# A change to a kernel

A Trainium2 kernel in raw Bass. Each change is traced through the code before it is run; then its result is given, and at the end why.

## The inputs

From the reference program:

~~~python
kernel_name = 'mk_gnn_preln_d4_gnn_r8_69f7ee'
~~~

The reference program's inputs, by name, type and shape:

~~~text
x: float32 [12500, 64]
src: int32 [200000]
dst: int32 [200000]
edge_attr_16: float32 [200000, 16]
edge_type_8: int32 [200000]
edge_weight: float32 [200000]
edge_weight1: float32 [200000, 1]
node_type_4: int32 [12500]
L0_gnn_Wk: float32 [4, 64, 64]
L0_gnn_Wq: float32 [4, 64, 64]
L0_gnn_Wv: float32 [4, 64, 64]
L0_gnn_Wa: float32 [4, 64, 64]
L0_gnn_rel_att: float32 [4, 8, 16, 16]
L0_gnn_rel_msg: float32 [4, 8, 16, 16]
L0_gnn_rel_pri: float32 [4, 8]
L1_gnn_Wa: float32 [64, 64]
L1_gnn_att_w: float32 [128, 1]
L1_gnn_Wg: float32 [64, 64]
L1_gnn_gate_w: float32 [192, 1]
L2_gnn_coeff: float32 [64, 4]
L3_gnn_W1: float32 [144, 64]
L3_gnn_b1: float32 [64]
L3_gnn_W2: float32 [144, 64]
L3_gnn_b2: float32 [64]
L3_gnn_W3: float32 [144, 64]
L3_gnn_b3: float32 [64]
~~~

## The kernel

This version passes the check below. Parts that the changes do not touch are left out, as marked.

~~~python
from contextlib import ExitStack
import numpy as np
import concourse.bass as bass
from concourse import mybir
ALU = mybir.AluOpType
ACT = mybir.ActivationFunctionType
AX = mybir.AxisListType.X
F32 = mybir.dt.float32
BF16 = mybir.dt.bfloat16
# ... lines 10 to 15 stand in the diff
D = 64
H = 4
HS = D // H
NT = 4
ET = 8
# ... lines 21 to 28 left out
C = 23
NC = J // C
assert NC * C == J
EP = P * J
# ... lines 33 to 36 left out
GRP = 14
# ... lines 38 to 41 left out
HOT = GROUPS * P // 2
# ... lines 43 to 45 left out
RING = 28
# ... lines 47 to 52 left out
ROUND = float(3 * 2 ** 22)
R0 = D + 2 * H
R1 = D + 3 + D
R3 = D + ED
G1 = 2 * D + 2
K17 = D + ED + 1
# ... lines 59 to 64 stand in the diff
PART = 1569
PARTS = 8
assert PART * PARTS > P * T and 2 * (SEGS + 1) <= 512
def wait(eng, sem, value):
    if isinstance(value, int) and value <= 0:
        return
    eng.wait_ge(sem, value)
    if not isinstance(value, int) and eng is CARRIER.get("sync"):
        eng.sem_inc(CARRIER["passed"], 1)
CARRIER = {}
def loop(eng, count, body):
    body(0)
    with eng.Fori(1, count) as i:
# ... lines 78 to 81 left out
def sl(i, scale, offset, size):
    start = i * scale + offset
    return slice(start, start + size) if isinstance(start, int) else bass.ds(start, size)
class Gnn:
    pass
def bc(ap, shape):
    return ap.to_broadcast(shape)
def alloc(nc, ctx):
    g = Gnn()
    def sb(name, shape, dt=F32):
        return ctx.enter_context(nc.sbuf_tensor(name, shape, dt))
    def dram(name, shape, dt=F32):
        return nc.dram_tensor(name, shape, dt, kind="Internal").ap()
    g.X = sb("X", [P, T, D])
    g.H = sb("Hn", [P, T, D])
    g.keep = sb("keep", [P, J])
    g.pen = sb("pen", [P, J])
# ... lines 99 to 104 stand in the diff
    g.end_i = sb("end_i", [P, T], I32)
    g.deg = sb("deg", [P, T])
    g.onehot_type = sb("types", [P, T, NT])
    g.ident = sb("ident", [P, P])
    g.allT = sb("allT", [P, P])
    g.penT = sb("penT", [P, P])
    g.iota = sb("iota", [P, P])
    g.iota_b = sb("iota_b", [P, P], BF16)
    g.Wkv = sb("Wkv", [P, 2, P])
    g.Wq = sb("Wq", [P, 2, D])
    g.Wout = sb("Wout", [P, NT * D])
    g.Wrel = sb("Wrel", [P, ET, P])
    g.W1 = sb("W1", [P, 132])
    g.w2row = sb("w2row", [P, D])
    g.a2row = sb("a2row", [P, D])
    g.spread_poly = sb("spread_poly", [P, GRP * D])
    g.Wz = sb("Wz", [P, 3, D])
    g.Wt = sb("Wt", [P, 3, D])
    g.E17 = sb("E17", [P, T, ED + 1])
    g.small = sb("small", [P, 8, T])
    g.arena = sb("arena", [P, ARENA])
# ... lines 126 to 130 left out
    g.end_tab = dram("end_tab", [NP, 1], I32)
    g.dst_tab = dram("dst_tab", [P * SEGS, SEG], I32)
# ... lines 133 to 136 left out
    g.tab0 = dram("tab0", [NP * ET, 2 * D])
    g.tab1 = dram("tab1", [NP, G1])
    g.tab3 = dram("tab3", [NP, D])
# ... lines 140 to 148 left out
def pool_sem(g, name):
    return g.new_pool_sem(name)
# ... lines 151 to 158 left out
def view(g, at, *shape, dt=F32):
    n = int(np.prod(shape))
# ... lines 161 to 169 left out
    if len(shape) == 2:
        ap = ap.rearrange("p (a b) -> p a b", b=shape[1])
    if len(shape) == 3:
        ap = ap.rearrange("p (a b c) -> p a b c", b=shape[1], c=shape[2])
    return ap, end
def kept_dst(g):
    return view(g, ARENA - JP, JP, dt=I32)[0]
def rows_of(flat, first, last):
    return flat[first * J:last * J].rearrange("(p j) -> p j", j=J)
NORM_OPS = 8
def norm_buffers(g, at):
    xs, at = view(g, at, GRP, D)
    mean, at = view(g, at, GRP)
    var, at = view(g, at, GRP)
    return (xs, mean, var), at
def norm_cols(nc, dve, g, i, bufs, s_n, s_root):
    v = nc.vector
    xs, mean, var = bufs
    cols, full = sl(i, GRP, 0, GRP), [P, GRP, D]
# ... lines 189 to 193 left out
    v.tensor_tensor(g.H[:, cols, :], g.X[:, cols, :], mean.unsqueeze(2).to_broadcast(full), ALU.subtract)\
# ... lines 195 to 204 left out
    v.scalar_tensor_tensor(out=g.H[:, cols, :], in0=g.H[:, cols, :], scalar=0.0,
                           in1=var.unsqueeze(2).to_broadcast(full), op0=ALU.max, op1=ALU.mult).then_inc(s_n, 1)
def norm_root(nc, act, i, bufs, s_n, s_root):
    act.wait_ge(s_n, i * NORM_OPS + 6)
# ... lines 209 to 214 stand in the diff
        "const", "dst_stored", "search_prepared", "differences", "row_steps", "row_samples", "less", "samples_taken", "segments"))
    s_att, s_attT, s_rel, s_wrel, s_late, s_lv, s_all = map(sem, (
        "att_turned", "att_copied", "att_multiplied", "relations", "late_products", "late_copied", "flags"))
    s_n, s_root, s_hm, s_tr, s_ht, s_kv, s_kvc, s_q, s_tab, s_tca, s_qdone = map(sem, (
        "norm", "root", "masked", "turned", "turned_copied", "kv", "kv_copied", "q_copied", "tab", "tab_copied", "q_stored"))
    s_start, s_look, s_d, s_one = map(sem, ("starts", "ends_stored", "d", "types"))
    s_win = pool_sem(g, "windows")
    s_lkd = pool_sem(g, "looked")
    s_scat = pool_sem(g, "scattered")
# ... lines 224 to 234 left out
    EARLY = 2 * GROUP
# ... lines 236 to 240 left out
    at = 0
    q, at = view(g, at, T, D)
    sq = q
    hm, at = view(g, at, GROUP, NT * D)
    ht, kv, tb = ([None] * 2 for _ in range(3))
    tb[0], at = view(g, at, 2, ET, 2 * D)
    ht[0], at = view(g, at, 4 * P)
    for b in range(2):
        kv[b], at = view(g, at, 2 * P)
    zeros, at = view(g, at, J)
    prev, at = view(g, at, 1, dt=I32)
    ty, at = view(g, at, T, dt=I32)
    tyf, at = view(g, at, T)
    ht[1], _ = view(g, at, 4 * P)
    att, at = view(g, at, ET, D)
    pri, at = view(g, at, ET)
    waT, at = view(g, at, 2 * D)
    vecs, at = view(g, at, 8)
    a2cols, at = view(g, at, P)
    steps_at = at
    steps, at = view(g, at, PART * PARTS, dt=BF16)
    attT, _ = view(g, at, ET, D)
    iota_i, at = view(g, at, PART, dt=I32)
    iota_h, at = view(g, at, PART, dt=F16)
# ... lines 265 to 267 left out
    begin_i, at = view(g, at, PARTS, dt=I32)
    begin, at = view(g, at, PARTS)
    heads, at = view(g, at, 1)
    limits, at = view(g, at, PARTS)
    bits, at = view(g, at, SEGS, dt=I32)
    samp, at = view(g, at, 2, S1, dt=BF16)
    delta, at = view(g, at, 2, S1, dt=BF16)
    dm, at = view(g, at, P)
    dm_b, at = view(g, at, P, dt=BF16)
    node_i, at = view(g, at, T1, dt=I32)
    node, at = view(g, at, T1)
    row, at = view(g, at, T1)
    inner_seg, at = view(g, at, T1)
    seg_i, at = view(g, at, T1, dt=I32)
    position, at = view(g, at, T1)
    part_i, at = view(g, at, 1, dt=I32)
    part, at = view(g, at, 1)
    look, at = view(g, at, 1, dt=I32)
    f, at = view(g, at, 8)
# ... lines 287 to 289 left out
    window, over = view(g, steps_at, T1, SEG, dt=I32)
    window_l, over = view(g, over, T1, SEG, dt=BF16)
# ... lines 292 to 297 stand in the diff
    blanks = g.q_start[0:EP, :].rearrange("(p j) f -> p (j f)", p=P).rearrange("p (b w) -> p b w", w=J)
    last = slice(P - 1, P)
    with ExitStack() as inner:
        bank = lambda n: inner.enter_context(nc.psum_tensor("fp_" + n, [P, 512], F32))
        ps_t = bank("turn")
        ps_k = [bank(f"kv{b}") for b in range(2)]
# ... lines 304 to 310 left out
        def _(sp):
            def load(out, in_, signal, slow=False):
                sp.dma_start(out, in_, allow_slow_non_contiguous=slow).then_inc(signal, 16)
            def edges_in(buf, flat, signal):
                load(buf[0:EVEN, :], rows_of(flat, 0, EVEN), signal)
                load(buf[EVEN:P - 1, :], rows_of(flat, EVEN, P - 1), signal)
                load(buf[last, 0:LAST], flat[(P - 1) * J:E].rearrange("(a j) -> a j", a=1), signal)
# ... lines 318 to 329 left out
            for buf, flat in ((src, a["src"]), (idx8, a["edge_type_8"]),
                              (g.pre[:, :], a["edge_weight1"].rearrange("e one -> (e one)"))):
                edges_in(buf, flat, s_ein)
            sp.wait_ge(s_pad, 5)
            sp.dma_start(g.s_start[0:EP, :].rearrange("(p j) a -> p (j a)", p=P), zeros).then_inc(s_zero, 16)
            for rows, width in ((g.rows0, R0), (g.rows1, R1), (g.rows3, R3), (g.rows3b, D)):
                sp.dma_start(rows[EP:EP + P, :], zeros[:, 0:width]).then_inc(s_zero, 16)
                sp.dma_start(rows[EP + P:EP + P + 1, :], zeros[0:1, 0:width]).then_inc(s_zero, 16)
            def blank(piece):
                sp.dma_start(blanks[:, piece, :], zeros.unsqueeze(1).to_broadcast([P, 2, J])).then_inc(s_zero, 16)
            for n in range(0, AHEAD, 2):
                blank(slice(n, n + 2))
# ... lines 342 to 404 left out
        def _(act):
            def load(out, in_, signal=s_w, slow=False):
                act.dma_start(out, in_, allow_slow_non_contiguous=slow).then_inc(signal, 16)
# ... lines 408 to 439 left out
            def copy_kv(i, y):
# ... lines 441 to 443 left out
                nc.scalar.copy(kv[b], ps_k[b][:, 0:2 * P]).then_inc(s_kvc, 1)
# ... lines 445 to 473 left out
        def _(pe):
# ... lines 475 to 479 left out
            for n, ts in enumerate(RUNS):
                wait(pe, s_less, n - 1)
                for slot, t in enumerate(ts):
                    rows = steps[:, t:t + (P - 1) * T + 1:T]
# ... lines 484 to 504 left out
            def project(i, y):
# ... lines 506 to 509 left out
                for z in range(2):
                    for k in range(2):
                        of = (2 * z + k) * P
                        nc.tensor.matmul(ps_k[b][:, z * P:z * P + P], g.Wkv[:, k, :], ht[b][:, of:of + P],
                                         start=(k == 0), stop=(k == 1))
                for z in range(2):
                    for k in range(2):
                        of = (2 * z + k) * P
# ... lines 518 to 557 left out
        def _(dve):
# ... lines 559 to 601 left out
            for n, ts in enumerate(RUNS):
# ... lines 603 to 606 left out
                v.tensor_tensor(less[n % 2][:, 0:k, :], samples[n % 2][:, 0:k, 0:SEGS],
                                node[:, ts[0]:ts[-1] + 1].unsqueeze(2).to_broadcast([P, k, SEGS]), ALU.is_lt).then_inc(s_less, 1)
# ... lines 609 to 619 left out
            v.tensor_scalar(row, row, float(J), None, ALU.mult).then_inc(s_d, 1)
# ... lines 621 to 625 left out
            def norm_mean(n, ts):
                full = [P, ts.stop - ts.start, D]
# ... lines 628 to 630 left out
                v.tensor_tensor(g.H[:, ts, :], g.X[:, ts, :], mean[:, ts].unsqueeze(2).to_broadcast(full), ALU.subtract)\
# ... lines 632 to 639 left out
            def norm_end(n, ts):
                full = [P, ts.stop - ts.start, D]
# ... lines 642 to 644 left out
                v.scalar_tensor_tensor(out=g.H[:, ts, :], in0=g.H[:, ts, :], scalar=0.0,
                                       in1=rstd[:, ts].unsqueeze(2).to_broadcast(full), op0=ALU.max, op1=ALU.mult)\
                 .then_inc(s_n, 1)
                dve.wait_ge(s_n, NORM_OPS * n + 8)
            def body(i, n):
                wait(dve, s_tr, i * PER)
                v.tensor_tensor(hm[:, 0:n, :].rearrange("p a (k f) -> p a k f", k=NT),
                                g.H[:, sl(i, GROUP, 0, n), :].unsqueeze(2).to_broadcast([P, n, NT, D]),
                                g.onehot_type[:, sl(i, GROUP, 0, n), :].unsqueeze(3).to_broadcast([P, n, NT, D]),
# ... lines 654 to 656 left out
            early, rest = slice(0, EARLY), slice(EARLY, T)
            norm_sum(0, early)
            norm_mean(0, early)
            dve.wait_ge(s_att, 1)
            v.tensor_copy(attT[0:D, :, :], ps_att[0:D, :, :]).then_inc(s_attT, 1)
            norm_var(0, early)
            dve.wait_ge(s_one, 1)
            for k in range(NT):
                ins = v.tensor_scalar(g.onehot_type[:, :, k], tyf, float(k), None, ALU.is_equal)
            ins.then_inc(s_one, 1)
            norm_end(0, early)
# ... lines 668 to 670 left out
            for t in range(ET):
                ins = v.tensor_scalar(g.Wrel[0:D, t, 0:D], ps_rel[0:D, t, :], pri[0:D, t:t + 1], float(HS) ** -0.5,
# ... lines 673 to 677 left out
            norm_var(1, rest)
            norm_end(1, rest)
            body(2, GROUP)
# ... lines 681 to 693 stand in the diff
            v.tensor_tensor(window_l, window, node.unsqueeze(2).to_broadcast([P, T1, SEG]), ALU.is_lt).then_inc(s_d, 1)
            dve.wait_ge(s_d, 5)
            v.tensor_reduce(inner_seg, window_l, AX, ALU.add).then_inc(s_d, 1)
# ... lines 697 to 700 left out
            v.tensor_scalar(node, node, float(EP), None, ALU.add)
# ... lines 702 to 711 left out
            v.tensor_scalar(g.end_i[:, :], ends, float(EP), None, ALU.add).then_inc(s_start, 1)
# ... lines 713 to 717 left out
            v.tensor_scalar(f[:, 1:2], part, float(J), float(J), ALU.mult, ALU.add)
# ... lines 719 to 734 left out
            v.tensor_scalar(g.penT[:, :], g.allT[:, :], 1.0, BIG, ALU.subtract, ALU.mult)
            dve.wait_ge(s_late, 2)
# ... lines 737 to 747 stand in the diff
                .then_inc(s_gath[b], 16)
def store_rows(eng, i, b, rows, width, out, s_rows, s_stored):
    wait(eng, s_rows, i * 2 + (b + 1))
    dest = rows[0:EP, :].rearrange("(p j) f -> p j f", p=P)[:, sl(i, 2 * C, b * C, C), 0:width]
    eng.dma_start(dest, out[b]).then_inc(s_stored[b], 16)
def to_psum(nc, act, copies, s_flags):
    for to, of in copies:
        ins = nc.scalar.copy(to, of)
    ins.then_inc(s_flags, 1)
def attention_edges_phase(nc, ctx, g):
    sem = lambda n: new_sem(nc, ctx, "ae_" + n)
    s_init, s_qt, s_qe, s_prod, s_score, s_max, s_diff, s_args, s_exp, s_half, s_second, s_wtd, s_rows = map(sem, (
# ... lines 760 to 771 stand in the diff
    qt, at = view(g, at, D, C1)
    mix, at = view(g, at, D, C1)
    a_, at = view(g, at, C, H)
    args_flat, at = view(g, at, 2 * C1 * H)
    args = args_flat.rearrange("p (a b h) -> p a b h", a=2, h=H)
    wts, at = view(g, at, C, H)
    ends, at = view(g, at, 2, 2 * H)
    q_rows = g.q_start[0:EP, :].rearrange("(p j) f -> p j f", p=P)
    dest = g.rows0[0:EP, :].rearrange("(p j) f -> p j f", p=P)
    HH = H // 2
    with nc.psum_tensor("ae_keep", [P, HF * C1], F32) as keep, nc.psum_tensor("ae_work", [P, HF * C1], F32) as work, \
# ... lines 783 to 786 left out
        @block.gpsimd
        def _(pool):
# ... lines 789 to 800 stand in the diff
            wait(sp, s_copied, NC)
            sp.dma_start(dest[:, (NC - 1) * C:NC * C, 0:R0], out).then_inc(s_st, 16)
            wait(sp, s_st, 16 * NC)
        @block.scalar
        def _(act):
            def take(c):
                cols = slice(c * C, c * C + C)
                wait(act, s_prod, 2 * c)
                nc.scalar.copy(keeps[:, :, 1:C1], g.keep[:, cols].unsqueeze(1).to_broadcast([P, HF, C])).then_inc(s_flags, 1)
                act.wait_ge(s_qin, 16 * (c + 1))
                nc.scalar.copy(qt[:, :, 1:C1], qin.rearrange("p j f -> p f j")).then_inc(s_qt, 1)
            def decays(h0):
                return nc.scalar.activation(works.rearrange("p (h d) j -> p h d j", h=HH),
                                            args[:, 0, :, h0:h0 + HH].rearrange("p j h -> p h j").unsqueeze(2)
# ... lines 815 to 817 left out
            for c in range(NC):
# ... lines 819 to 826 left out
                act.wait_ge(s_rows, c + 1)
# ... lines 828 to 830 left out
        def _(dve):
# ... lines 832 to 841 left out
            v.memset(mix[:, :, 0], 0.0).then_inc(s_init, 1)
            dve.wait_ge(s_init, 3)
# ... lines 844 to 850 stand in the diff
                dve.wait_ge(s_qt, c + 1)
                for x in range(2):
                    n = 2 * c + x + 1
                    fs = slice(x * HF, x * HF + HF)
                    wait(dve, s_prod, n - 1)
                    wait(dve, s_qc, n - 1)
# ... lines 857 to 863 stand in the diff
                     .then_inc(s_prod, 1)
                dve.wait_ge(s_prod, 2 * c + 2)
                v.tensor_reduce(a_, kv[:, :, 0:D].rearrange("p j (h d) -> p j h d", h=H), AX, ALU.add)\
# ... lines 867 to 876 left out
                v.tensor_tensor(args[:, 0, 1:C1], g.pen[:, cols].unsqueeze(2).to_broadcast([P, C, H]),
# ... lines 878 to 886 left out
                v.tensor_tensor(mix[:, :, 1:C1].rearrange("p (h d) j -> p j h d", h=H),
                                kv[:, :, D:2 * D].rearrange("p j (h d) -> p j h d", h=H),
                                prob.unsqueeze(3).to_broadcast([P, C, H, HS]), ALU.mult).then_inc(s_wtd, 1)
                dve.wait_ge(s_den, c + 1)
                dve.wait_ge(s_wtd, c + 1)
                for x in range(2):
# ... lines 893 to 901 left out
                    ins.then_inc(s_rows if x else s_half, 1)
                dve.wait_ge(s_rows, c + 1)
    return out
def carry_phase(nc, ctx, g, tag, rows, width, last, soft, peak=None):
    sem = lambda n: new_sem(nc, ctx, tag + "_" + n)
    s_v, s_pe, s_a, s_put = map(sem, ("v", "pe", "a", "put"))
    s_row = pool_sem(g, "fixed_rows")
    at = ARENA - 13 * (P + 2)
    bufs = []
    for _ in range(11):
        x, at = view(g, at, P + 1)
        bufs.append(x)
    rep, carry_m, carry_s, decay, own, own_s, back_m, back_s, top, row_rep, peak_carry = bufs
    row, _ = view(g, ARENA - 13 * (P + 2) - 140, width)
    with nc.psum_tensor(tag + "_t", [P, 512], F32) as ps, nc.psum_tensor(tag + "_b", [P, 512], F32) as pb, \
# ... lines 917 to 920 left out
        def _(pool):
# ... lines 922 to 925 left out
            pool.indirect_dma_start(out=rows, out_offset=fix, in_=row, in_offset=None).then_inc(s_row, 16)
# ... lines 927 to 1005 left out
def attention_end_phase(nc, ctx, g, agg):
    sem = lambda n: new_sem(nc, ctx, "ao_" + n)
# ... lines 1008 to 1010 left out
    s_hmm, s_rows, s_gate, s_tabd = map(sem, ("h_multiplied", "table_rows", "gate", "tabd"))
    s_tab = [sem(f"tab{b}") for b in range(2)]
    s_end = [pool_sem(g, f"ends{n}") for n in range(GROUPS)]
    g.s_scattered = pool_sem(g, "scattered")
    W = 132
    HALF = GRP // 2
    at = T * R0
    sel, at = view(g, at, GRP, NT * D)
    ht, rows, msg = ([None] * 2 for _ in range(3))
    for b in range(2):
        ht[b], at = view(g, at, 4, P)
        rows[b], at = view(g, at, GRP, W)
        msg[b], at = view(g, at, GRP, D)
    den, at = view(g, at, GRP, H)
    upd, at = view(g, at, GRP, D)
    dots, at = view(g, at, GRP, D)
    norm, at = norm_buffers(g, at)
# ... lines 1028 to 1036 left out
    with ExitStack() as inner:
# ... lines 1038 to 1056 left out
        def _(sp):
            for i in range(GROUPS):
                wait(sp, s_rows, len(THREES) * (i + 1))
# ... lines 1060 to 1067 left out
        def _(dve):
            v = nc.vector
            def take(i):
# ... lines 1071 to 1073 left out
                v.tensor_scalar(den, agg[:, cols, D:D + H], 1e-30, None, ALU.max).then_inc(s_v, 1)
                dve.wait_ge(s_v, i * 2 + 1)
                v.reciprocal(den, den).then_inc(s_v, 1)
# ... lines 1077 to 1079 left out
                v.tensor_tensor(msg[i % 2].rearrange("p t (h d) -> p t h d", h=H),
                                agg[:, cols, 0:D].rearrange("p t (h d) -> p t h d", h=H),
                                den.unsqueeze(3).to_broadcast([P, GRP, H, HS]), ALU.mult).then_inc(s_msg, 1)
# ... lines 1083 to 1107 left out
            def keep_gate(i):
                dve.wait_ge(s_rows, len(THREES) * (i + 1))
                v.tensor_copy(g.small[:, 7, i * GRP:i * GRP + GRP], rows[i % 2][:, :, 131]).then_inc(s_gate, 1)
# ... lines 1111 to 1120 left out
        def _(act):
# ... lines 1122 to 1135 left out
            def rows_of_group(i):
                turned_rows(i, 0)
                for w, ys in enumerate(THREES):
# ... lines 1139 to 1147 left out
                    ins.then_inc(s_rows, 1)
# ... lines 1149 to 1155 left out
        def _(pe):
# ... lines 1157 to 1161 left out
            def out_of_group(i):
# ... lines 1163 to 1166 left out
                for u, ys in enumerate(FOURS):
                    n = turn_of_message(i, u)
                    pe.wait_ge(s_ht, n + 1)
                    for y in ys:
                        z, slot = y // 2, y % 2
                        if slot == 0:
                            wait(pe, s_sel, i * len(TWOS) + z - 1)
                        for b in range(2):
                            r = slice(b * D, b * D + D)
                            ins = nc.tensor.matmul(ps_o[b][z % 2][:, slot * NT * D:(slot + 1) * NT * D],
# ... lines 1177 to 1179 left out
            def rows_of_group(i):
# ... lines 1181 to 1183 left out
                for w, ys in enumerate(THREES):
# ... lines 1185 to 1188 left out
                    wait(pe, s_rows, i * len(THREES) + w)
                    for slot, y in enumerate(ys):
                        for b in range(2):
                            r = slice(b * D, b * D + D)
                            ins = nc.tensor.matmul(ps_r[b][:, slot * W:slot * W + W], ht[n % 2][r, slot, :], g.W1[r, :],
# ... lines 1194 to 1220 left out
def gated_edges_phase(nc, ctx, g):
    sem = lambda n: new_sem(nc, ctx, "ge_" + n)
    s_init, s_x, s_max, s_diff, s_args, s_exp, s_wtd, s_rows = map(sem, (
# ... lines 1224 to 1233 stand in the diff
    mix, at = view(g, at, D, C1)
    e, at = view(g, at, C)
    u, at = view(g, at, C)
    args, at = view(g, at, 2, C1)
    wts, at = view(g, at, C)
    ends, at = view(g, at, 2, 3)
    DEN, U, M, GM = D, D + 1, D + 2, D + 3
    s_flags, s_den = sem("flags"), sem("weights")
    s_first, s_sin, s_spread = pool_sem(g, "first"), sem("spread_in"), sem("spread")
    fv, at = view(g, at, 1)
    dest = g.rows1[0:EP, :].rearrange("(p j) f -> p j f", p=P)
    with nc.psum_tensor("ge_pen", [P, HF * C1], F32) as pen_flat, nc.psum_tensor("ge_decay", [P, HF * C1], F32) as decay_flat, \
# ... lines 1246 to 1250 left out
        @block.gpsimd
        def _(pool):
# ... lines 1253 to 1264 stand in the diff
        @block.scalar
        def _(act):
            act.wait_ge(s_init, 1)
            for c in range(NC):
                cols = slice(c * C, c * C + C)
                wait(act, s_rows, c)
                nc.scalar.copy(pens[:, :, 1:C1], g.pen[:, cols].unsqueeze(1).to_broadcast([P, HF, C]))
                nc.scalar.copy(pre, g.pre[:, cols]).then_inc(s_flags, 1)
                act.wait_ge(s_args, c + 1)
                nc.scalar.activation(decays, args[:, 0].unsqueeze(1).to_broadcast([P, HF, C1]), ACT.Exp)
                nc.scalar.activation(prob, args[:, 1, 1:C1], ACT.Exp).then_inc(s_exp, 1)
                nc.scalar.activation(wts, args[:, 1, 1:C1], ACT.Exp).then_inc(s_den, 1)
                act.wait_ge(s_rows, c + 1)
# ... lines 1278 to 1282 left out
        def _(dve):
# ... lines 1284 to 1292 left out
            v.tensor_tensor_scan(out=g.spread[:, :], data0=g.keep[:, :], data1=g.spread[:, :], initial=fv,
                                 op0=ALU.mult, op1=ALU.add).then_inc(s_spread, 1)
            dve.wait_ge(s_spread, 1)
            dve.wait_ge(s_init, 1)
# ... lines 1297 to 1309 stand in the diff
                wait(dve, s_copied, c)
                v.tensor_tensor(peak[:, :, 1:C1].rearrange("p f j -> p j f"), r[:, :, D:2 * D],
                                pre.unsqueeze(2).to_broadcast([P, C, D]), ALU.mult).then_inc(s_x, 1)
                dve.wait_ge(s_x, c * 3 + 1)
                v.tensor_tensor(e, e, g.spread[:, cols], ALU.add).then_inc(s_x, 1)
# ... lines 1315 to 1337 left out
                v.tensor_tensor(mix[:, :, 1:C1].rearrange("p f j -> p j f"), r[:, :, 0:D],
                                prob.unsqueeze(2).to_broadcast([P, C, D]), ALU.mult).then_inc(s_wtd, 1)
# ... lines 1340 to 1342 left out
                dve.wait_ge(s_wtd, c + 1)
# ... lines 1344 to 1347 left out
                ins.then_inc(s_rows, 1)
    return out
def gated_end_phase(nc, ctx, g, a, agg):
    sem = lambda n: new_sem(nc, ctx, "po_" + n)
    s_v, s_a, s_n, s_root, s_g, s_gsum = map(sem, ("v", "a", "norm", "root", "g", "g_sums"))
    s_pad, s_load, s_tabd, s_sin, s_w, s_prep = map(sem, ("pad", "load", "tabd", "spread_in", "w", "prepared"))
    s_scan, s_d, s_hot, s_hot_lo, s_stat, s_cnt = map(sem, ("spread", "data", "hot", "hot_lo", "stationary", "counted"))
# ... lines 1355 to 1359 left out
    s_end = [pool_sem(g, f"ends{n}") for n in range(GROUPS)]
    s_scat, s_first = pool_sem(g, "scattered"), pool_sem(g, "first")
    full = [P, GRP, D]
    OPS = 10
    at = T * R1
    prod, at = view(g, at, GRP, D)
    rden, at = view(g, at, GRP)
    deg1, at = view(g, at, GRP)
    mean, at = view(g, at, GRP)
    gate, at = view(g, at, GRP)
    norm, at = norm_buffers(g, at)
    early = at
    at = early
    hi, at = view(g, at, J)
    lo, at = view(g, at, J, dt=BF16)
    w6, at = view(g, at, J)
    iota_hi, at = view(g, at, HOT, dt=F16)
    iota_lo, at = view(g, at, LOW, CN, dt=BF16)
    second, at = view(g, at, D)
    mask, at = view(g, at, GRP)
    fv, at = view(g, at, 1)
    one, at = view(g, at, 1)
# ... lines 1382 to 1386 left out
    quot, at = view(g, 0, J)
    near_q, at = view(g, at, J)
    assert at <= early
    ring, at = view(g, 0, RING, HOT, dt=BF16)
# ... lines 1391 to 1395 left out
    second_wide, at = view(g, at, 2 * P, CN, dt=BF16)
    assert at <= early
    flat = g.H[:, :, :].rearrange("p t f -> p (t f)")
# ... lines 1399 to 1401 left out
    at = 0
    u_sb, at = view(g, at, GROUPS, P)
# ... lines 1404 to 1412 left out
    with ExitStack() as inner:
# ... lines 1414 to 1416 left out
        half = HOT
# ... lines 1418 to 1443 left out
        def _(sp):
# ... lines 1445 to 1461 left out
            sp.dma_start(g.spread[:, :], g.s_start[0:EP, :].rearrange("(p j) a -> p (j a)", p=P)).then_inc(s_sin, 16)
# ... lines 1463 to 1556 left out
        def _(dve):
# ... lines 1558 to 1597 left out
            v.tensor_scalar(quot, g.src[:, :], 1.0 / LOW, 0.5 / LOW - 0.5, ALU.mult, ALU.add).then_inc(s_prep, 1)
# ... lines 1599 to 1601 left out
            v.tensor_copy(iota_lo, g.iota[:, 0:LOW].unsqueeze(2).to_broadcast([P, LOW, CN])).then_inc(s_prep, 1)
# ... lines 1603 to 1616 left out
            v.tensor_tensor(second[0:STAT, :], second[0:STAT, :], g.spread_poly[0:STAT, 0:D], ALU.add).then_inc(s_prep, 1)
            dve.wait_ge(s_prep, 9)
            v.tensor_tensor(g.spread_poly[0:STAT, :].rearrange("p (l f) -> p l f", f=D),
                            mask[0:STAT, :].unsqueeze(2).to_broadcast([STAT, GRP, D]),
                            second[0:STAT, :].unsqueeze(1).to_broadcast([STAT, GRP, D]), ALU.mult).then_inc(s_prep, 1)
# ... lines 1622 to 1645 left out
            def hot(n):
# ... lines 1647 to 1650 left out
                v.tensor_scalar(ring[:, n % RING, :], iota_hi, hi[:, n:n + 1], None, ALU.is_equal).then_inc(s_hot, 1)
# ... lines 1652 to 1690 left out
            def centre(n):
# ... lines 1692 to 1695 left out
                v.tensor_tensor(x.rearrange("p (h t) f -> p h (t f)", h=2), x.rearrange("p (h t) f -> p h (t f)", h=2),
                                ps_x[n % 2][:, :, 0:half], ALU.add).then_inc(s_x, 1)
# ... lines 1698 to 1702 left out
                v.tensor_tensor(g.H[:, tiles, :], x, mu[:, tiles].unsqueeze(2).to_broadcast([P, k, D]), ALU.subtract)\
# ... lines 1704 to 1729 left out
def conv_layer(nc, ctx, g, a, k, out_rows):
    sem = lambda n: new_sem(nc, ctx, f"cv{k}_" + n)
    s_init, s_flags, s_rows = map(sem, ("init", "flags", "rows"))
    s_in, s_copied, s_st, s_chained = map(sem, ("taken", "copied", "stored", "chained"))
    s_scaled, s_tr, s_ht, s_mm, s_z = map(sem, ("scaled", "turned", "turned_copied", "multiplied", "z"))
    s_last, s_chain, s_back, s_put, s_degs, s_zx = map(sem, ("last_turned", "chain", "carry_back", "put", "degs", "zx"))
    s_ctr, s_cht, s_cmm, s_sum, s_relu, s_out = map(sem, (
# ... lines 1737 to 1742 stand in the diff
    units = units_of([UNIT] * 11 + [4, 4, 2])
    ring = 3 if paired else 2
    s_end = [pool_sem(g, f"ends{n}") for n in range(len(units))]
    width = R3 if k == 0 else D
# ... lines 1747 to 1749 left out
    at = 0
    rin, ea, hd = ([None] * 2 for _ in range(3))
    for b in range(2):
        rin[b], at = view(g, at, C, D)
    rows, at = view(g, at, C, width)
    for b in range(2):
        ea[b], at = view(g, at, C, ED)
    chain, at = view(g, at, width, C1)
    z, at = view(g, at, T, D)
# ... lines 1759 to 1761 left out
    ht = [None] * ring
    for b in range(ring):
        ht[b], at = view(g, at, turned)
    carry, at = view(g, at, P + 1)
    row, at = view(g, at, width)
    cat, at = view(g, at, T, K_T)
    last = rows[:, C - 1, :]
    dest = table_rows[0:EP, :].rearrange("(p j) f -> p j f", p=P)
    flat = a["edge_attr_16"]
    attrs = flat[0:(P - 1) * J, :].rearrange("(p j) f -> p j f", j=J)
    last_attrs = flat[(P - 1) * J:E, :].rearrange("(p j) f -> p j f", j=LAST)
    with ExitStack() as inner:
        bank = lambda n, w=512: inner.enter_context(nc.psum_tensor(f"cv{k}_{n}", [P, w], F32))
        keep = bank("keep", HF * C1)
        keeps = keep[:, :].rearrange("p (f j) -> p f j", j=C1)
# ... lines 1777 to 1785 stand in the diff
            pool.wait_ge(s_put, 1)
            pool.indirect_dma_start(out=table_rows, out_offset=fix, in_=row, in_offset=None).then_inc(s_row, 16)
            pool.wait_ge(s_row, 32)
            pool.wait_ge(s_last, 1)
            for n, tiles in enumerate(units):
                for t in tiles:
                    ends = bass.IndirectOffsetOnAxis(ap=g.end_i[:, t:t + 1].bitcast(U32), axis=0)
                    pool.indirect_dma_start(out=cat[:, t, 0:width], out_offset=None, in_=table_rows, in_offset=ends)\
                        .then_inc(s_end[n], 16)
        @block.sync
        def _(sp):
            def load_attrs(c):
                b = c % 2
                cols = slice(c * C, c * C + C)
# ... lines 1800 to 1804 left out
            if paired:
                wait(sp, s_blank, 1)
                for half in (slice(0, D), slice(D, P)):
                    sp.dma_start(g.Wkv[half, k - 1, half], a[f"L3_gnn_W{k + 1}"][D:2 * D, :]).then_inc(s_pair, 16)
            wait(sp, s_init, 1)
# ... lines 1810 to 1821 stand in the diff
                done = n + 1
                if k < 2:
                    wait(sp, s_relu, done)
                    sp.dma_start(g.tab3.rearrange("(p t) f -> p t f", t=T)[:, t0:t1, :], g.H[:, t0:t1, :])\
# ... lines 1826 to 1840 left out
        def _(act):
            def take(c):
                b, cols = c % 2, slice(c * C, c * C + C)
                act.wait_ge(s_init, 2)
                wait(act, s_rows, c)
                nc.scalar.copy(keeps[:, :, 1:C1], g.keep[:, cols].unsqueeze(1).to_broadcast([P, HF, C])).then_inc(s_flags, 1)
# ... lines 1847 to 1853 stand in the diff
                nc.scalar.copy(chain[:, 0:D, 1:C1], rin[b].rearrange("p j f -> p f j")).then_inc(s_in, 1)
            def give(c):
                act.wait_ge(s_rows, c + 1)
                wait(act, s_st, 16 * c)
                nc.scalar.copy(rows.rearrange("p j f -> p f j"), chain[:, :, 1:C1]).then_inc(s_copied, 1)
# ... lines 1859 to 1869 left out
                nc.scalar.copy(ht[b][0:K_Z, 0:P], ps_t[b][0:K_Z, 0:P]).then_inc(s_ht, 1)
            def copy_z(t):
# ... lines 1872 to 1878 stand in the diff
                    if t + 1 < T:
                        scale(t + 1)
                    copy_turned(t)
                    if t:
                        copy_z(t - 1)
# ... lines 1884 to 1889 stand in the diff
                h = g.H[:, tiles[0]:tiles[-1] + 1, :].rearrange("p t f -> p (t f)")
                nc.scalar.activation(h, h, ACT.Relu).then_inc(s_relu, 1)
            depth = P if paired else K_T
            for q, tiles in enumerate(units):
                n = len(tiles) * P // (2 if paired else 1)
                act.wait_ge(s_ctr, q + 1)
                wait(act, s_cmm, q - ring + 1)
                nc.scalar.copy(ht[q % ring][0:depth, 0:n], ps_t[q % ring][0:depth, 0:n]).then_inc(s_cht, 1)
# ... lines 1898 to 1902 left out
        def _(pe):
# ... lines 1904 to 1919 left out
            nc.tensor.transpose(ps_t[0][0:width, 0:P], last, g.ident[:, :]).then_inc(s_last, 1)
            pe.wait_ge(s_chain, 2)
            nc.tensor.transpose(ps_t[1][:, 0:width], carry[0:width, 0:P], g.ident[0:width, 0:width]).then_inc(s_back, 1)
# ... lines 1923 to 1926 left out
            def turn_rows(q):
                tiles = units[q]
                pe.wait_ge(s_end[q], 16 * len(tiles))
                wait(pe, s_cht, q - ring + 1)
                if paired:
                    for x, t in enumerate(tiles[::2]):
                        ins = nc.tensor.transpose(ps_t[q % ring][:, x * P:x * P + P], cat[:, t:t + 2, :].rearrange("p a f -> p (a f)"),
                                                  g.ident[:, :])
                else:
                    for x, t in enumerate(tiles):
                        ins = nc.tensor.transpose(ps_t[q % ring][0:K_T, x * P:x * P + P], cat[:, t, :], g.ident[:, :])
                ins.then_inc(s_ctr, 1)
            def multiply_rows(q):
                pe.wait_ge(s_cht, q + 1)
                wait(pe, s_sum, q - ring + 1)
# ... lines 1942 to 1959 left out
        def _(dve):
# ... lines 1961 to 1968 left out
            flat = chain.rearrange("p f j -> p (f j)")
            for c in range(NC):
                dve.wait_ge(s_flags, c + 1)
                dve.wait_ge(s_in, c + 1)
# ... lines 1973 to 1977 left out
                ins.then_inc(s_rows, 1)
# ... lines 1979 to 1986 left out
            v.tensor_tensor(row, row, ps_t[1][:, 0:width], ALU.add).then_inc(s_put, 1)
# ... lines 1988 to 2046 left out
~~~

## The check

Each version is built for the chip and then run in the instruction-level simulator with its race detector on. The run must end, and the outputs must be finite and agree with the reference within bounds. A version can fail by a data race, a semaphore race, a deadlock, NaN or inf, wrong values, a read of memory that it has not written, or a refusal by the build. The simulator fills memory that was never written with NaN and refuses most reads of bytes that still belong to an earlier tile.

## Change 1, to the kernel above

~~~diff
--- before.py
+++ after.py
@@ -10,6 +10,7 @@
 F16 = mybir.dt.float16
 I32 = mybir.dt.int32
 U32 = mybir.dt.uint32
+U8 = mybir.dt.uint8
 P = 128
 N = 12500
 E = 200000
@@ -59,6 +60,11 @@
 BATCH = 3
 UNIT = 8
 ARENA = 25600
+LISTED = 64
+LOADS = 16
+ATT_SHARE = (2, 5)
+CONV_SHARE = (3, 4)
+SP_ROWS = 80
 SEG = 32
 SEGS = -(-J // SEG)
 JP = SEGS * SEG
@@ -99,6 +105,7 @@
     g.pre = sb("pre", [P, J])
     g.src = sb("src", [P, J], I32)
     g.spread = sb("spread", [P, J])
+    g.lists = sb("lists", [P, 3, LISTED], I32)
     g.first = sb("first", [P, 1], I32)
     g.fix = sb("fix", [P, 1], I32)
     g.start_i = sb("start_i", [P, T], I32)
@@ -209,6 +216,7 @@
     nc.scalar.activation(bufs[2], bufs[2], ACT.Sqrt).then_inc(s_root, 1)
 def first_phase(nc, ctx, g, a):
     sem = lambda n: new_sem(nc, ctx, "fp_" + n)
+    s_listed = sem("listed")
     s_pad, s_din, s_xin, s_ein, s_w, s_wlate, s_wconv, s_zero = map(sem, (
         "pad", "dst_in", "x_in", "edges_in", "weights_in", "late_weights_in", "conv_weights_in", "zeroed"))
     s_const, s_dst, s_prep, s_diff, s_oh, s_samp, s_less, s_taken, s_seg = map(sem, (
@@ -292,6 +300,7 @@
     tb[1], over = view(g, over, 2, ET, 2 * D)
     assert over <= steps_at + PART * PARTS // 2 + PART + -(-PART // 2)
     src, idx8 = g.src[:, :], g.spread[:, :].bitcast(I32)
+    scaled = g.spread_poly[:, 0:3 * LISTED].bitcast(I32).rearrange("p (a b) -> p a b", b=LISTED)
     mean, var, rstd, ends, start, has = (g.small[:, k, :] for k in (0, 1, 2, 3, 6, 7))
     tab = g.tab0.rearrange("(p t e) c -> t p (e c)", t=T, e=ET)
     q_tab = g.q_tab.rearrange("(p t) f -> p t f", t=T)
@@ -681,13 +690,22 @@
             dve.wait_ge(s_ein, 16 * 10)
             v.tensor_tensor(g.keep[:, 0:1], dst[:, 0:1], prev, ALU.is_equal)
             v.tensor_tensor(g.keep[:, 1:J], dst[:, 1:J], dst[:, 0:J - 1], ALU.is_equal).then_inc(s_all, 1)
-            v.scalar_tensor_tensor(out=idx8, in0=src, scalar=float(ET), in1=idx8, op0=ALU.mult, op1=ALU.add)
+            v.scalar_tensor_tensor(out=idx8, in0=src, scalar=float(ET), in1=idx8, op0=ALU.mult, op1=ALU.add)\
+             .then_inc(s_listed, 1)
             dve.wait_ge(s_all, 1)
             v.tensor_scalar(g.pen[:, :], g.keep[:, :], 1.0, BIG, ALU.subtract, ALU.mult)
             v.tensor_reduce(f[:, 7:8], g.keep[:, :], AX, ALU.min).then_inc(s_all, 1)
             v.memset(g.allT[:, :], 0.0).then_inc(s_all, 1)
             dve.wait_ge(s_all, 3)
             v.tensor_scalar(g.allT[:, :], g.allT[:, :], f[:, 7:8], None, ALU.add).then_inc(s_all, 1)
+            dve.wait_ge(s_listed, 1)
+            for x, (of, width) in enumerate(((idx8, 2 * D), (src, G1), (src, D))):
+                column = of.rearrange("p (c j) -> p c j", j=C)[:, 0:LISTED, C - 1]
+                ins = v.tensor_scalar(scaled[:, x, :], column, 4.0 * width, None, ALU.mult)
+            ins.then_inc(s_listed, 1)
+            dve.wait_ge(s_listed, 2)
+            for x in range(3):
+                v.transpose(g.lists[:, x, :], scaled[:, x, :])
             with dve.Fori(3, MIDDLE) as i:
                 body(i, GROUP)
             dve.wait_ge(s_win, 16 * T1)
@@ -737,11 +755,33 @@
             v.tensor_copy(g.W1[:, 2 * D:2 * D + 1], ps_w[:, 256:257])
             v.tensor_copy(g.W1[:, 2 * D + 2:2 * D + 3], ps_w[:, 257:258])
             v.tensor_copy(g.a2row[:, :], ps_w[:, 260:260 + D])
-def gather_columns(pool, table, idx, rows, s_gath, s_rows):
+def aided(c, share):
+    num, den = share
+    return int(c < LISTED and (c + 1) * num // den > c * num // den)
+def gathered(c, share, ring):
+    return 16 * sum(C - aided(x, share) for x in range(c % ring, c + 1, ring))
+def side_of(c, share):
+    n = sum(aided(x, share) for x in range(c))
+    return n % 4, (n // 4 + 1) * 16 * P
+def fetch_rows(nc, eng, engine, row_list, table, c, chunks, dest, signal):
+    size = dest.shape[-1] * 4
+    flat = table.rearrange("n f -> (n f)").bitcast(U8)
+    for k in chunks:
+        p = k * LOADS
+        at = p % 32 + c // 32 * 32
+        _, values = nc.values_load_multi_w_load_instructions(
+            row_list[p // 32 * 32 + c % 32:p // 32 * 32 + c % 32 + 1, at:at + LOADS], engines=[engine], min_val=0,
+            max_val=(table.shape[0] - 1) * size,
+            skip_runtime_bounds_check_because="byte offsets of the rows that the indirect gathers use too")
+        for x, value in enumerate(values):
+            eng.dma_start(dest[p + x:p + x + 1, C - 1, :].bitcast(U8), flat[bass.ds(value, size)].unsqueeze(0))\
+               .then_inc(signal, 16)
+def gather_columns(pool, table, idx, rows, s_gath, s_rows, share):
+    ring = len(rows)
     for c in range(NC):
-        b = c % 2
-        wait(pool, s_rows, c - 1)
-        for j in range(C):
+        b = c % ring
+        wait(pool, s_rows, c - ring + 1)
+        for j in range(C - aided(c, share)):
             at = c * C + j
             pool.indirect_dma_start(out=rows[b][:, j, :], out_offset=None, in_=table,
                                     in_offset=bass.IndirectOffsetOnAxis(ap=idx[:, at:at + 1].bitcast(U32), axis=0))\
@@ -760,12 +800,13 @@
         "init", "q_taken", "q_spread", "products", "scores", "maxima", "diffs", "exp_args", "exps", "first_half",
         "second_exps", "weighted", "rows"))
     s_qin, s_st, s_copied, s_chained, s_cm, s_qc = map(sem, ("q_in", "stored", "copied", "chained", "carried", "q_carried"))
-    s_gath = [pool_sem(g, f"gathered{b}") for b in range(2)]
+    s_gath = [pool_sem(g, f"gathered{b}") for b in range(3)]
+    s_side = [sem(f"side{n}") for n in range(4)]
     s_first = pool_sem(g, "first")
     s_flags, s_den = sem("flags"), sem("weights")
     at = 0
-    kvr = [None] * 2
-    for b in range(2):
+    kvr = [None] * 3
+    for b in range(3):
         kvr[b], at = view(g, at, C, 2 * D)
     qin, at = view(g, at, C, D)
     out, at = view(g, at, C, R0)
@@ -789,12 +830,18 @@
             pool.indirect_dma_start(out=mix[:, :, :].rearrange("p f j -> p (f j)")[:, 0:D], out_offset=None, in_=g.q_tab,
                                     in_offset=bass.IndirectOffsetOnAxis(ap=g.first[:, 0:1].bitcast(U32), axis=0))\
                 .then_inc(s_first, 16)
-            gather_columns(pool, g.tab0, g.spread, kvr, s_gath, s_wtd)
+            gather_columns(pool, g.tab0, g.spread, kvr, s_gath, s_wtd, ATT_SHARE)
         @block.sync
         def _(sp):
             for c in range(NC):
                 wait(sp, s_qt, c)
                 sp.dma_start(qin, q_rows[:, c * C:c * C + C, :]).then_inc(s_qin, 16)
+                for later in (0, 1):
+                    if aided(c + later, ATT_SHARE):
+                        wait(sp, s_wtd, c + later - 2)
+                        chunks = range(0, P // LOADS // 2) if later else range(P // LOADS // 2 if c else 0, P // LOADS)
+                        fetch_rows(nc, sp, mybir.EngineType.SP, g.lists[:, 0, :], g.tab0, c + later, chunks,
+                                   kvr[(c + later) % 3], s_side[side_of(c + later, ATT_SHARE)[0]])
                 if c:
                     wait(sp, s_copied, c)
                     sp.dma_start(dest[:, (c - 1) * C:c * C, 0:R0], out).then_inc(s_st, 16)
@@ -844,7 +891,7 @@
             for c in range(NC):
                 b, cols = c % 2, slice(c * C, c * C + C)
                 old = ends[:, 1 - b, :]
-                kv = kvr[b]
+                kv = kvr[c % 3]
                 if c:
                     v.tensor_copy(old, out[:, C - 1, D:R0]).then_inc(s_cm, 1)
                 dve.wait_ge(s_flags, c + 1)
@@ -857,7 +904,10 @@
                     v.tensor_tensor_scan(out=work[:, :], data0=keep[:, :], data1=qts[:, x * HF * C1:(x + 1) * HF * C1],
                                          initial=0.0, op0=ALU.mult, op1=ALU.add).then_inc(s_qe, 1)
                     if x == 0:
-                        dve.wait_ge(s_gath[b], (c // 2 + 1) * 16 * C)
+                        dve.wait_ge(s_gath[c % 3], gathered(c, ATT_SHARE, 3))
+                        if aided(c, ATT_SHARE):
+                            n, full = side_of(c, ATT_SHARE)
+                            dve.wait_ge(s_side[n], full)
                     dve.wait_ge(s_qe, n)
                     v.tensor_copy(qt[:, fs, 0], works[:, :, C]).then_inc(s_qc, 1)
                     v.tensor_tensor(kv[:, :, fs], kv[:, :, fs], works[:, :, 1:C1].rearrange("p f j -> p j f"), ALU.mult)\
@@ -1224,10 +1274,11 @@
         "init", "scores", "maxima", "diffs", "exp_args", "exps", "weighted", "rows"))
     s_st = [sem("stored" + str(b)) for b in range(2)]
     s_st, s_copied, s_chained, s_cm = map(sem, ("stored", "copied", "chained", "carried"))
-    s_gath = [pool_sem(g, f"gathered{b}") for b in range(2)]
+    s_gath = [pool_sem(g, f"gathered{b}") for b in range(3)]
+    s_side = [sem(f"side{n}") for n in range(4)]
     at = 0
-    rin = [None] * 2
-    for b in range(2):
+    rin = [None] * 3
+    for b in range(3):
         rin[b], at = view(g, at, C, G1)
     out, at = view(g, at, C, R1)
     peak, at = view(g, at, D, C1)
@@ -1253,12 +1304,19 @@
             pool.indirect_dma_start(out=fv, out_offset=None, in_=g.s_tab,
                                     in_offset=bass.IndirectOffsetOnAxis(ap=g.first[:, 0:1].bitcast(U32), axis=0))\
                 .then_inc(s_first, 16)
-            gather_columns(pool, g.tab1, g.src, rin, s_gath, s_wtd)
+            gather_columns(pool, g.tab1, g.src, rin, s_gath, s_wtd, ATT_SHARE)
         @block.sync
         def _(sp):
             sp.wait_ge(g.s_scattered, 16 * T)
             sp.dma_start(g.spread[:, :], g.s_start[0:EP, :].rearrange("(p j) a -> p (j a)", p=P)).then_inc(s_sin, 16)
             for c in range(NC):
+                for later in (1, 2) if c else (0, 1, 2):
+                    if aided(c + later, ATT_SHARE):
+                        wait(sp, s_wtd, c + later - 2)
+                        half = P // LOADS // 2
+                        chunks = range(0, half) if later == 2 else range(half if c else 0, 2 * half)
+                        fetch_rows(nc, sp, mybir.EngineType.SP, g.lists[:, 1, :], g.tab1, c + later, chunks,
+                                   rin[(c + later) % 3], s_side[side_of(c + later, ATT_SHARE)[0]])
                 wait(sp, s_copied, c + 1)
                 sp.dma_start(dest[:, c * C:c * C + C, 0:R1], out).then_inc(s_st, 16)
             wait(sp, s_st, 16 * NC)
@@ -1297,13 +1355,16 @@
             peaks, mixes = (x.rearrange("p f j -> p (f j)") for x in (peak, mix))
             for c in range(NC):
                 b = c % 2
-                r, cols = rin[b], slice(c * C, c * C + C)
+                r, cols = rin[c % 3], slice(c * C, c * C + C)
                 old = ends[:, 1 - b, :]
                 if c:
                     dve.wait_ge(s_rows, c)
                     v.tensor_copy(old, out[:, C - 1, D:GM]).then_inc(s_cm, 1)
                 dve.wait_ge(s_flags, c + 1)
-                dve.wait_ge(s_gath[b], (c // 2 + 1) * 16 * C)
+                dve.wait_ge(s_gath[c % 3], gathered(c, ATT_SHARE, 3))
+                if aided(c, ATT_SHARE):
+                    n, full = side_of(c, ATT_SHARE)
+                    dve.wait_ge(s_side[n], full)
                 v.tensor_tensor(e, r[:, :, 2 * D], pre, ALU.mult)
                 v.tensor_tensor(u, r[:, :, 2 * D + 1], pre, ALU.mult)
                 wait(dve, s_chained, c)
@@ -1737,6 +1798,7 @@
         "rows_turned", "rows_copied", "rows_multiplied", "summed", "relu", "out"))
     s_ea = [sem(f"attrs{b}") for b in range(2)]
     s_gath = [pool_sem(g, f"gathered{b}") for b in range(2)]
+    s_side = [sem(f"side{n}") for n in range(4)]
     s_row = pool_sem(g, "fixed_rows")
     s_blank, s_pair = sem("pair_blank"), sem("pair_in")
     paired = k > 0
@@ -1777,9 +1839,13 @@
         ps_t = [bank(f"t{b}", turned) for b in range(ring)]
         ps_o = [bank(f"o{b}") for b in range(ring)]
         block = inner.enter_context(nc.Block())
+        def side_rows(eng, engine, c, chunks):
+            if aided(c, CONV_SHARE):
+                fetch_rows(nc, eng, engine, g.lists[:, 2, :], g.tab3, c, chunks, rin[c % 2],
+                           s_side[side_of(c, CONV_SHARE)[0]])
         @block.gpsimd
         def _(pool):
-            gather_columns(pool, g.tab3, g.src, rin, s_gath, s_in)
+            gather_columns(pool, g.tab3, g.src, rin, s_gath, s_in, CONV_SHARE)
             fix = bass.IndirectOffsetOnAxis(ap=g.fix[:, 0:1].bitcast(U32), axis=0)
             pool.wait_ge(s_st, 16 * NC)
             pool.indirect_dma_start(out=row, out_offset=None, in_=table_rows, in_offset=fix).then_inc(s_row, 16)
@@ -1810,12 +1876,17 @@
             if k == 0:
                 for c in range(2):
                     load_attrs(c)
+            early, late = range(0, SP_ROWS // LOADS // 2), range(SP_ROWS // LOADS // 2, SP_ROWS // LOADS)
+            for c in range(2):
+                side_rows(sp, mybir.EngineType.SP, c, range(0, SP_ROWS // LOADS))
             for c in range(NC):
                 wait(sp, s_in, c + 1)
                 if k == 0 and c + 2 < NC:
                     load_attrs(c + 2)
+                side_rows(sp, mybir.EngineType.SP, c + 2, early)
                 wait(sp, s_copied, c + 1)
                 sp.dma_start(dest[:, c * C:c * C + C, :], rows).then_inc(s_st, 16)
+                side_rows(sp, mybir.EngineType.SP, c + 2, late)
             n_out = 0
             for n, tiles in enumerate(units):
                 t0, t1 = tiles.start, tiles.stop
@@ -1847,7 +1918,10 @@
                 if c:
                     nc.scalar.copy(chain[:, :, 0], chain[:, :, C]).then_inc(s_chained, 1)
                     act.wait_ge(s_chained, c)
-                act.wait_ge(s_gath[b], (c // 2 + 1) * 16 * C)
+                act.wait_ge(s_gath[b], gathered(c, CONV_SHARE, 2))
+                if aided(c, CONV_SHARE):
+                    n, full = side_of(c, CONV_SHARE)
+                    act.wait_ge(s_side[n], full)
                 if k == 0:
                     act.wait_ge(s_ea[b], 16 * sum(2 + (LAST > x * C) for x in range(b, c + 1, 2)))
                     nc.scalar.copy(chain[:, D:R3, 1:C1], ea[b].rearrange("p j f -> p f j"))
@@ -1872,7 +1946,10 @@
                 b = t % 2
                 act.wait_ge(s_mm, t + 1)
                 nc.scalar.copy(z[:, t, :], ps_o[b][:, 0:D]).then_inc(s_z, 1)
+            of_act = range(SP_ROWS // LOADS, P // LOADS)
             scale(0)
+            for c in range(2):
+                side_rows(act, mybir.EngineType.Activation, c, of_act)
             for c in range(NC):
                 take(c)
                 for t in range(c * BATCH, min(c * BATCH + BATCH, T)):
@@ -1884,6 +1961,9 @@
                 if c * BATCH < T <= c * BATCH + BATCH:
                     copy_z(T - 1)
                 give(c)
+                if len(of_act):
+                    act.wait_ge(s_in, c + 1)
+                    side_rows(act, mybir.EngineType.Activation, c + 2, of_act)
             def relu(q):
                 tiles = units[q]
                 act.wait_ge(s_sum, q + 1)
~~~

### Trace

1. The hunks, in diff order.
   - U8 is added, along with LISTED=64, LOADS=16, the two shares and SP_ROWS=80.
   - `g.lists` [P,3,64] I32 is a new SBUF tensor of 768 B per partition.
   - First phase: new `s_listed`; `scaled` is a view of `g.spread_poly`; DVE scales column C-1 of each chunk and transposes it into `g.lists`.
   - New helpers `aided`, `gathered`, `side_of`, `fetch_rows`; `gather_columns` gets a share and a ring.
   - Attention edges: `kvr` becomes 3 buffers, `s_gath` 3, `s_side` 4; SP fetches rows; DVE waits change.
   - Gated edges: the same for `rin`, from `g.lists[:, 1, :]`.
   - Convolution: `s_side`, rows fetched by SP (80) and ACT (48), and an ACT wait in `take`.

2. Sizes. E/P gives J=1564, so NC=68 chunks of C=23. Does `g.lists` still fit?
   - X and H take 50176 B. Five J-wide tensors take 31280 B.
   - Types through `small` (matrices, weights, `spread_poly`, E17, `deg`, `start_i`, `end_i`) take 27664 B.
   - The arena takes 102400 B; `first` and `fix` take 8 B. The sum is 211528 B, and 212296 B with `lists`.
   - About 208 KiB is about 212,800 B, so the printed tensors fit by a few hundred bytes. Lines 126 to 130 are left out and may hold more.
   - In the arena, three `kvr` take 8832 words and three `rin` 8970. The attention views end near 15.5k of 25600.

3. List contents. The scaled values are idx8*512 and src*520 or src*256. Each is a small integer (below 2^18, or src*65 below 2^20) times a power of two, so the fp32 product is exact.
   - The 32x32 block transpose gives lists[32q+r, 32s+k] = scaled[32q+k, 32s+r].
   - `fetch_rows` reads row `p//32*32 + c%32`, columns `p%32 + c//32*32` onward, which is scaled[p+x, c]. For c=33, p=48: row 33, columns 48 to 63, giving scaled[48..63, 33]. Right.

4. First-phase order. idx8 increments `s_listed` to 1 and DVE waits for 1; the three scalings end with 2, and DVE waits for 2 before the transposes. Later phases read the lists in other blocks. What else uses `spread_poly` in the first phase is left out. The RAW chain here is waited for.

5. Ring-3 gathers. For chunk c Pool waits `s_wtd` >= c-2, so chunk c-3 has passed its weighting, the same reader the old ring relied on. `gathered(2, ATT_SHARE, 3)` = 16*22 = 352, matching 22 gathers; `gathered(5, ATT_SHARE, 3)` = 16*(22+23) = 720, matching as well. c=67 uses slot 1 and sums chunks 1, 4, ..., 67. No mismatch.

6. Side counts. ATT_SHARE marks c=2, 4, 7, 9, ..., 62 (25 chunks). `side_of` rotates four semaphores with 128 increments of 16 each: c=2 gives (0, 2048), c=4 (1, 2048), c=12 (0, 4096). The next user of a semaphore is ten chunks later, behind the `s_wtd` wait, so two chunks never mix in one count. CONV_SHARE marks c%4 = 1, 2, 3, 48 chunks, with a largest wait of 24576.

7. Attention SP order. Chunk c' has rows 0 to 63 fetched at iteration c'-1 and rows 64 to 127 at c'; both wait `s_wtd` >= c'-2. At c=1, c'=2 waits nothing and `kvr[2]` is fresh. At c=3 SP waits 2, which chunk 1 supplies from inputs issued earlier. No cycle is visible.

8. Attention DVE, the same lines traced by hand. In the x loop:
   - `n = 2 * c + x + 1`, then the two waits on n-1, then the scan into `work` with `.then_inc(s_qe, 1)`.
   - Inside `if x == 0:` the new lines are `n, full = side_of(c, ATT_SHARE)` and `dve.wait_ge(s_side[n], full)`.
   - After that block stands the old `dve.wait_ge(s_qe, n)`, followed by `v.tensor_copy(qt[:, fs, 0], works[:, :, C])`.
   
   Does n still hold the scan's number? For c=0, x=0 the chunk is not aided: n=1, the wait is `s_qe` >= 1, right. For c=2, x=0: n=5 at first, then it is rebound to 0. The wait becomes `s_qe` >= 0, while chunks 0 and 1 already left `s_qe` at 4. For c=4, n goes from 9 to 1. For c=62, the index is 24, n becomes 0 and the needed value is 125. For x=1, n is computed afresh and the wait is right.

9. Does any other wait cover the scan at c=2, x=0? The waits on `s_gath[2]` and `s_side[0]` are met by DMAs, which do not depend on this scan. The `s_prod` and `s_qc` waits come before it. So `tensor_copy` of `works[:, :, C]`, the last column the scan writes, directly follows the scan on the same engine with no wait. The multiply of `kv` by `works[:, :, 1:C1]` follows too. The Trainium skill's VectorE page states that a same-engine read after write is not made safe by the drain: the tail of what the previous instruction wrote is read stale without a semaphore. Nothing orders this pair.

10. Gated phase. The same rebinding of `n` occurs there, but the printed lines that follow use c, not n; the lines between are partly left out. SP chunks: c'=2 whole at c=0, later ones half at c'-2 and half at c'-1, all behind `s_wtd` >= c'-2. At c=5 the first half of chunk 7 waits `s_wtd` >= 5, from chunk 4, whose side rows were issued by iteration 3. No cycle is visible.

11. Convolution. SP refills `rin[c%2]` for chunk c+2 after `s_in` >= c+1; ACT does so after its own `s_in` wait. At c=1, chunk 3 gets rows 0 to 31, 32 to 79 and 80 to 127, 128 in all. `take(3)` waits 2048 on `s_side[2]`. The SP store for c=1 precedes the late rows and needs only `give(1)`. This closes.

12. Weighing. The buffer refills and counts hold. The wait on `s_qe` is lost at every aided attention chunk, beginning with c=2, on every schedule, because the value is fixed while the program is built. It leaves an unordered write and read of the PSUM `work` tensor. Stale values could follow, but the race detector should report the unordered pair first. The forecast is a data race in the attention edges phase.

Verdict before the run: it fails with a data race (chance of passing: 5 in 100).

### Result

The version failed with a data race.

~~~text
RaceCondition: Single-core race (core 0)
READ(ae_work) without proper synchronization with prior op WRITE(ae_work) which is DVE instruction #209, but this READ is only synchronized with DVE instructions through #207.
Prior Instruction I-18077 : DVE TensorScalarPtr wait:S[ae_q_carried]>=4 out=[dt.float32@ae_work_set:[[768, 128], [1, 768]]] in=[dt.float32@ae_keep_set:[[768, 128], [1, 768]], 0, dt.float32@arena_set+11960:[[25600, 128], [1, 768]]] op0=AluOpType.mult reverse0=False op1=AluOpType.add reverse1=False apply_transpose=False is_tensor_scalar_addr=False is_scalar_tensor_tensor=True is_tensor_tensor_scan=True negate_second_output=False  update:S[ae_q_spread]++1
Current Instruction I-18081 : DVE TensorCopy wait:S[ae_q_spread]>=0 out=[dt.float32@arena_set+11960:[[25600, 128], [24, 32]]] in=[dt.float32@ae_work_set+23:[[768, 128], [24, 32]]]  update:S[ae_q_carried]++1
~~~

## Trying a fix

Step 8 found this: `S[ae_q_carried]>=4` on I-18077 is n - 1 with n = 5, so c = 2, x = 0. I-18081 waits `S[ae_q_spread]>=0` after `n, full = side_of(c, ATT_SHARE)`. A separate name restores 5; other printed unpackings clobber no live count.

~~~diff
--- before.py
+++ after.py
@@ -907,6 +907,6 @@
                         dve.wait_ge(s_gath[c % 3], gathered(c, ATT_SHARE, 3))
                         if aided(c, ATT_SHARE):
-                            n, full = side_of(c, ATT_SHARE)
-                            dve.wait_ge(s_side[n], full)
+                            side, full = side_of(c, ATT_SHARE)
+                            dve.wait_ge(s_side[side], full)
                     dve.wait_ge(s_qe, n)
                     v.tensor_copy(qt[:, fs, 0], works[:, :, C]).then_inc(s_qc, 1)
~~~

With `side` separate, `dve.wait_ge(s_qe, n)` asks for 5 at c = 2 and for 2 * c + 1 at every chunk, which the preceding scan supplies, so no new cycle arises. Space and DMA counts stay as they were. The remaining risk is a fault that the early stop hid in the gated or convolution phases, whose refills and side counts balance in the printed lines; whether their tables are complete before SP reads them rests partly on left-out lines. Chance of passing: 83 in 100.

The patched version passed the check.

The run confirms that renaming the index cures the fault at each aided attention chunk: the copy waits for its own scan again. The patch keeps every side fetch and the third buffer. The same two lines in the gated loop and in `take` still assign `n`, where the printed lines read no other count through it; a distinct name would be tidier there. The patched version was not run on a chip.

## Why change 1 failed

The rule is that of the Trainium skill's VectorE page: a DVE read of what the previous DVE instruction wrote is not made safe by the DRAIN after each instruction; here it needs a wait on that writer or an explicit drain. Before the change nothing between `n = 2 * c + x + 1` and `dve.wait_ge(s_qe, n)` rebound the name, so that wait covered the scan.

A chip could be harmed too: the skill page measured a stale tail in a `tensor_copy` right after its writer. This PSUM pair on a chip is not run, and a late DMA wait might hide it.

The trace in hindsight. The forecast was right, and by the real cause. Steps 8 and 9 decided it, and they hold.

Step 10 is false where it says "c'=2 whole at c=0". At c=0, `later == 2` gives `range(0, half)`, so chunk 2 gets rows 0 to 63 there and rows 64 to 127 at c=1. The no-cycle finding does not depend on it. Step 1 says "column C-1 of each chunk", but `[:, 0:LISTED, C - 1]` takes only the first 64 of the 68 chunks; nothing later in the trace rests on that.

Steps 2 and 4 left points open on left-out lines: further allocations and other uses of `spread_poly`. The patched version keeps those parts and passed, which settles them for the check only. Step 10 left open other uses of `n` in the gated loop. The patched version keeps that rebinding and passed, so it did no harm that the check can see.

To carry over. When a change inserts an assignment between a loop's counter and a later wait that uses it, check whether the new name reuses the counter's, and recompute the wait value on the first trip that takes the new branch.
